# A change to a kernel

A Trainium2 kernel in raw Bass. Each change is traced through the code before it is run; then its result is given, and at the end why.

## The inputs

From the reference program:

~~~python
kernel_name = 'mk_prb_d4_jaxref_r8_578ae8'
~~~

The reference program's inputs, by name, type and shape:

~~~text
L0_attn_x: float32 [8, 512, 128]
L0_attn_Wq: float32 [128, 128]
L0_attn_bq: float32 [128]
L0_attn_Wk: float32 [128, 128]
L0_attn_bk: float32 [128]
L0_attn_Wv: float32 [128, 128]
L0_attn_bv: float32 [128]
L0_attn_temperature: float32 [16, 1, 1]
L0_ffn_w_gate: int32 [384, 128]
L0_ffn_w_up: int32 [384, 128]
L0_ffn_w_down: int32 [128, 384]
L1_attn_Wq: float32 [128, 128]
L1_attn_bq: float32 [128]
L1_attn_Wk: float32 [128, 128]
L1_attn_bk: float32 [128]
L1_attn_Wv: float32 [128, 128]
L1_attn_bv: float32 [128]
L1_attn_Wo: float32 [128, 128]
L1_attn_bo: float32 [128]
L1_ffn_r1_w: float32 [64, 134]
L1_ffn_r1_b: float32 [64]
L1_ffn_r2_w: float32 [32, 64]
L1_ffn_w_up: float32 [32, 512, 128]
L1_ffn_w_down: float32 [32, 128, 256]
L1_ffn_a_up: float32 [16, 256, 128]
L1_ffn_a_down: float32 [16, 128, 128]
L2_attn_Wq: float32 [128, 128]
L2_attn_Wk: float32 [128, 128]
L2_attn_Wv: float32 [128, 128]
L2_attn_Wm1: float32 [32, 128]
L2_attn_bm1: float32 [32]
L2_attn_Wm2: float32 [16, 32]
L2_attn_bm2: float32 [16]
L2_attn_Wproj: float32 [128, 128]
L2_attn_Wfc: float32 [512, 128]
L2_attn_Wcp: float32 [128, 512]
L2_ffn_w_g: float32 [8, 128]
L2_ffn_c_fc: float32 [8, 128, 512]
L2_ffn_c_proj: float32 [8, 512, 128]
L3_attn_Wq: float32 [128, 128]
L3_attn_Wk: float32 [128, 128]
L3_attn_Wv: float32 [128, 128]
L3_attn_Wb: float32 [128, 4]
L3_attn_conv_q_w: float32 [128, 4]
L3_attn_conv_k_w: float32 [128, 4]
L3_attn_conv_v_w: float32 [128, 4]
L3_attn_ms_w3: float32 [128, 3]
L3_attn_ms_w15: float32 [128, 15]
L3_attn_ms_w31: float32 [128, 31]
L3_attn_kernel_mix_w: float32 [96, 32]
L3_attn_channel_mixer_w: float32 [128, 128]
L3_attn_fusion_w1: float32 [140, 256]
L3_attn_fusion_b1: float32 [256]
L3_attn_fusion_w2: float32 [256, 12]
L3_attn_fusion_b2: float32 [12]
L3_attn_o_norm_w: float32 [32]
L3_attn_Wo: float32 [128, 128]
L3_ffn_v_first: float32 [4, 256, 128]
L3_ffn_capital_shares: float32 [3]
L3_ffn_ln1_w: float32 [128]
L3_ffn_ln1_b: float32 [128]
L3_ffn_ln2_w: float32 [128]
L3_ffn_ln2_b: float32 [128]
L3_ffn_Wr: float32 [128, 128]
L3_ffn_Wv: float32 [128, 128]
L3_ffn_Wo: float32 [128, 128]
L3_ffn_Ws: float32 [128, 128]
L3_ffn_K_rwkv: float32 [2, 128, 512]
L3_ffn_V_rwkv: float32 [2, 512, 128]
L3_ffn_conf_rwkv: float32 [2, 128]
L3_ffn_W1: float32 [128, 128]
L3_ffn_W2: float32 [128, 128]
L3_ffn_W3: float32 [128, 128]
L3_ffn_conf_trans: float32 [128]
L3_ffn_w_diff: float32 [128]
L3_ffn_W_aff: float32 [128, 3]
L3_ffn_W_bridge: float32 [128, 128]
~~~

## The kernel

This version passes the check below. Parts that the changes do not touch are left out, as marked.

~~~python
from contextlib import ExitStack
import numpy as np
import concourse.bass as bass
from concourse import mybir
F32 = mybir.dt.float32
I32 = mybir.dt.int32
U32 = mybir.dt.uint32
BF16 = mybir.dt.bfloat16
ALU = mybir.AluOpType
ACT = mybir.ActivationFunctionType
AX = mybir.AxisListType
NB, T, C = 8, 512, 128
R = T // 128
NTOK = NB * T
H0 = 16
HD = C // H0
# ... lines 17 to 20 left out
    def sb(self, name, shape, dt=F32):
        return self.ctx.enter_context(self.nc.sbuf_tensor(name, shape, dt))
    def ps(self, name, shape, dt=F32):
        return self.ctx.enter_context(self.nc.psum_tensor(name, shape, dt))
    def sem(self, name):
        self.sems.append(self.nc.alloc_semaphore(name))
        return self.sems[-1]
# ... lines 28 to 31 left out
def layer_norm(nc, g, tag, src, dst, dst_T, scale=1.0, bias=None):
    ctx = ExitStack()
    with ctx:
# ... lines 35 to 41 left out
        X = src[:].rearrange("p b r c -> p (b r) c")
        XN = dst[:].rearrange("p b r c -> p (b r) c")
        def bc(v):
            return v[:].unsqueeze(2).broadcast_to([128, NB * R, C])
        with nc.Block() as block:
            @block.vector
            def _(v):
                v.tensor_reduce(mean[:], X, AX.X, ALU.add)
# ... lines 50 to 56 left out
                v.tensor_reduce(rstd[:], square[:], AX.X, ALU.add)
# ... lines 58 to 60 left out
                v.reciprocal(mean[:], rstd[:])
# ... lines 62 to 64 left out
            def _(a):
                a.wait_ge(var_ready, 1)
                a.activation(rstd[:], rstd[:], ACT.Sqrt).then_inc(std_ready, 1)
                for b in range(NB):
                    a.wait_ge(turned, b + 1)
                    a.activation(dst_T[:, b].rearrange("c (p r) -> c r p", r=R),
                                 ps[:, b % 2].rearrange("c (r p) -> c r p", r=R), ACT.Identity, scale=scale,
                                 bias=0.0 if bias is None else bias).then_inc(copied, 1)
            @block.tensor
            def _(pe):
                pe.wait_ge(xn_ready, 1)
                for b in range(NB):
                    if b >= 2:
                        pe.wait_ge(copied, b - 1)
                    for r in range(R):
                        m = pe.transpose(ps[:, b % 2, r * 128:(r + 1) * 128], dst[:, b, r, :], g.ident[:])
                    m.then_inc(turned, 1)
TERMS = 6
LEFT_PART = (0, 0, 1, 0, 2, 1)
RIGHT_PART = (0, 1, 0, 2, 0, 1)
def split_parts(v, x, rest, parts):
    v.tensor_copy(parts[0], x)
    v.drain()
    v.tensor_tensor(rest, x, parts[0], ALU.subtract)
    v.drain()
    v.tensor_copy(parts[1], rest)
    v.drain()
    v.tensor_tensor(rest, rest, parts[1], ALU.subtract)
    v.drain()
    return v.tensor_copy(parts[2], rest)
def load_heads(sp, rows, dst, b, half, order, sem):
# ... lines 96 to 107 stand in the diff
            Wq, Wk, Wv = (k1.sb(f"a0_w{n}", [C, C]) for n in "qkv")
            bkv = k1.sb("a0_bkv", [128, 2, C])
            bq = k1.sb("a0_bq", [C, 1])
            temp = k1.sb("a0_temp", [128, 1])
            xb = k1.sb("a0_xb", [C, 2, T])
            KV = k1.sb("a0_KV", [128, 2, 2 * T])
            rest = k1.sb("a0_rest", [128, 2 * T])
            parts = k1.sb("a0_parts", [128, 2, 3, 2 * T], BF16)
# ... lines 116 to 121 stand in the diff
                    for t, src in ((Wq[:], w["L0_attn_Wq"]), (Wk[:], w["L0_attn_Wk"]), (Wv[:], w["L0_attn_Wv"]),
                                   (bkv[:, 0], w["L0_attn_bk"].unsqueeze(0).broadcast_to([128, C])),
                                   (bkv[:, 1], w["L0_attn_bv"].unsqueeze(0).broadcast_to([128, C])),
                                   (bq[:], w["L0_attn_bq"].unsqueeze(1)),
                                   (temp[:], w["L0_temp_rows"])):
                        sp.dma_start(t, src).then_inc(S["loaded"], 16)
# ... lines 128 to 138 stand in the diff
                    for s in range(2):
                        pool.tensor_copy(xb[:, s], g.XT[:, s]).then_inc(S["xb_ready"], 1)
                    with pool.Fori(0, NB // 2 - 1) as i:
                        for s in range(2):
                            pool.wait_ge(S["kv_read"], i * 2 + s + 1)
# ... lines 144 to 150 stand in the diff
                    pe.wait_ge(S["loaded"], 7 * 16)
                    with pe.Fori(0, NB // 2) as i:
                        for s in range(2):
                            pe.wait_ge(S["xb_ready"], i * 2 + s + 1)
                            xr = xb[:, s].rearrange("c (p r) -> c r p", r=R)
                            for n, W in enumerate((Wk, Wv)):
                                for r in range(R):
                                    pe.matmul(ps[s][:, n, r * C:(r + 1) * C], xr[:, r], W[:], start=True, stop=True)
                            pe.matmul(ps[s][:, 2], Wq[:], xb[:, s], start=True, stop=True).then_inc(S["projected"], 1)
                @block.scalar
                def _(a):
                    a.wait_ge(S["loaded"], 7 * 16)
                    with a.Fori(0, NB // 2) as i:
                        for s in range(2):
                            b = i * 2 + s
                            a.wait_ge(S["projected"], b + 1)
                            a.activation(QT[:, b], ps[s][:, 2].rearrange("c (p r) -> c r p", r=R), ACT.Identity,
                                         bias=bq[:]).then_inc(S["q_read"], 1)
                @block.vector
                def _(v):
                    v.wait_ge(S["loaded"], 7 * 16)
                    with v.Fori(0, NB // 2) as i:
                        for s in range(2):
                            b = i * 2 + s
                            v.drain()
                            v.wait_ge(S["projected"], b + 1)
                            for n in range(2):
                                m = v.tensor_tensor(KV[:, s, n * T:(n + 1) * T].rearrange("p (r c) -> p r c", r=R),
                                                ps[s][:, n].rearrange("p (r c) -> p r c", r=R),
                                                bkv[:, n].unsqueeze(1).broadcast_to([128, R, C]), ALU.add)
                            m.then_inc(S["kv_read"], 1)
                            v.drain()
                            v.tensor_scalar(KV[:, s, 0:T], KV[:, s, 0:T], temp[:], None, ALU.mult)
                            v.drain()
# ... lines 185 to 290 stand in the diff
    with ctx:
        k = Core(nc, ctx)
        wi = [k.sb(f"f0_wi{n}", [C, NH * 128], I32) for n in range(3)]
        wf = [k.sb(f"f0_wf{n}", [C, NH * 128]) for n in range(3)]
        sig = k.sb("f0_sig", [128, T])
        Hd = k.sb("f0_H", [128, NH, T])
        ps_g = k.ps("f0_g", [128, NH, T])
        ps_u = k.ps("f0_u", [128, NH, T])
        ps_o = k.ps("f0_o", [128, T])
        S = {n: g.sem(f"f0_{n}") for n in ("loaded", "weights", "gu", "sig", "h", "out", "added")}
        with nc.Block() as block:
            @block.sync
            def _(sp):
                for t, n in zip(wi, ("L0_wgT", "L0_wuT", "L0_wdT")):
                    sp.dma_start(t[:], w[n]).then_inc(S["loaded"], 16)
            @block.vector
            def _(v):
                v.wait_ge(S["loaded"], 48)
                for n in range(3):
                    v.tensor_copy(wf[n][:], wi[n][:])
# ... lines 311 to 314 left out
                with v.Fori(0, NB) as b:
# ... lines 316 to 323 left out
                    v.tensor_tensor(xb, xb, ps_o[:], ALU.add)
# ... lines 325 to 334 left out
            def _(pe):
                pe.wait_ge(S["weights"], 1)
                with pe.Fori(0, NB) as b:
# ... lines 338 to 342 left out
                    for r in range(R):
                        for m_ in range(NH):
                            m = pe.matmul(ps_o[:, r * C:(r + 1) * C], Hd[:, m_].rearrange("h (p r) -> h r p", r=R)[:, r],
                                          wf[2][:, m_ * 128:(m_ + 1) * 128], start=(m_ == 0), stop=(m_ == NH - 1))
                    m.then_inc(S["out"], 1)
def attention1(nc, g, w):
    SCALE = float(1.0 / np.sqrt(HD))
    HH = H0 // 2
    VW = 9 * HD
    KR = HD * TERMS
    VF = 656
    ctx = ExitStack()
    with ctx:
        k = Core(nc, ctx)
        rows_q, rows_k = (nc.dram_tensor(f"a1_rows_{n}", (NB, 3, 2, 64, T), BF16, kind="Internal").ap() for n in "qk")
        v_rows = nc.dram_tensor("a1_v_rows", (NB, 128, R, C), F32, kind="Internal").ap()
        max_rows = nc.dram_tensor("a1_max_rows", (3, H0 * R // 2, 128), BF16, kind="Internal").ap()
        c1 = ExitStack()
        with c1:
# ... lines 362 to 367 left out
            QK = k1.sb("a1_QK", [128, 2 * T])
            t2 = k1.sb("a1_t2", [128, 2 * T])
            parts = k1.sb("a1_parts", [128, 2, 3, 2 * T], BF16)
# ... lines 371 to 375 left out
            spilled = [g.sem(f"a1p_spilled{i}") for i in range(2)]
            with nc.Block() as block:
                @block.sync
                def _(sp):
                    for t, src in ((W, w["L1_W"]), (bqk, w["L1_bqk"]),
                                   (bv, w["L1_attn_bv"].unsqueeze(0).broadcast_to([128, C])), (trig, w["rope"])):
                        sp.dma_start(t[:], src).then_inc(S["loaded"], 16)
                    with sp.Fori(0, NB // 2) as i:
                        for s in range(2):
                            b = i * 2 + s
                            sp.wait_ge(S["parts_ready"], b + 1)
                            for n, rows in enumerate((rows_q, rows_k)):
                                sp.dma_start(rows[b].rearrange("t u p s -> (u p) t s"),
                                             parts[:, s, :, n * T:(n + 1) * T]).then_inc(spilled[s], 16)
                            sp.dma_start(v_rows[b], Vb[:, s]).then_inc(spilled[s], 16)
                    for s in range(2):
                        sp.wait_ge(spilled[s], NB // 2 * 48)
                @block.gpsimd
                def _(pool):
# ... lines 395 to 397 left out
                    with pool.Fori(0, NB // 2 - 1) as i:
# ... lines 399 to 401 left out
                        for s in range(2):
                            pool.wait_ge(spilled[s], i * 48 + 48)
# ... lines 404 to 424 left out
                def _(v):
                    v.wait_ge(S["loaded"], 4 * 16)
                    with v.Fori(0, NB // 2) as i:
                        for s in range(2):
# ... lines 429 to 440 left out
                            v.tensor_tensor(Vb[:, s], ps_v[s][:].rearrange("p (r c) -> p r c", r=R),
                                            bv[:].unsqueeze(1).broadcast_to([128, R, C]), ALU.add
                                            ).then_inc(S["v_read"], 1)
                            v.drain()
                            split_parts(v, QK[:], t2[:], [parts[:, s, n] for n in range(3)]
# ... lines 446 to 450 left out
        Qh, Kh = (k.sb(f"a1_{n}h", [128, H0, T], BF16) for n in "QK")
        Vb = k.sb("a1_V", [128, R, C])
        V1 = k.sb("a1_V1", [128, R, 2, VF])
        nmax = [k.sb(f"a1_nmax{i}", [128, HH, R]) for i in range(2)]
# ... lines 455 to 457 left out
        NE = 6
        E = k.sb("a1_E", [128, NE, 2, T])
        OZ = k.sb("a1_OZ", [VW, 2, T])
        rZ = k.sb("a1_rZ", [64, T])
        ps_s = [k.ps(f"a1_scores{i}", [128, 2, T]) for i in range(2)]
        ps_f = k.ps("a1_first", [128, 2, T])
        ps_o = k.ps("a1_out", [128, T])
        ps_p = k.ps("a1_proj", [128, T])
        S = {n: g.sem(f"a1_{n}") for n in (
            "loaded", "zeroed", "v_loaded", "v_ready", "first_scores", "max_ready", "max_turned", "max_split",
            "max_spilled", "max_moved", "scores_ready", "exp_ready", "used", "sum_ready", "spread", "out_read",
            "y_ready", "y_read")}
        head_sem = [g.sem(f"a1_heads{i}") for i in range(2)]
        NU = H0 * 2
        NHU = NU // 2
# ... lines 473 to 475 left out
        def wait(eng, sem, b, n):
            value = b + n
            if not isinstance(value, int) or value > 0:
                eng.wait_ge(sem, value)
        def batches(eng, body):
            body(0, False, True)
            with eng.Fori(1, NB - 1) as b:
                body(b, True, True)
            body(NB - 1, True, False)
        with nc.Block() as block:
            @block.sync
            def _(sp):
                sp.dma_start(bo[:], w["L1_attn_bo"].unsqueeze(0).broadcast_to([128, C])).then_inc(S["loaded"], 16)
                sp.dma_start(Wo[:], w["L1_Wo"]).then_inc(S["loaded"], 16)
                sp.dma_start(sel[64:VW], w["sum_spread"]).then_inc(S["loaded"], 16)
                sp.wait_ge(S["zeroed"], 1)
                for n in range(3):
                    sp.dma_start(Kh[KR + n:KR + n + 1], w["ones_row"]).then_inc(S["loaded"], 16)
                def load(b, half):
                    load_heads(sp, rows_q, Qh, b, half, LEFT_PART, head_sem[half])
                    load_heads(sp, rows_k, Kh, b, half, RIGHT_PART, head_sem[half])
                def max_to_rows(b, half):
# ... lines 498 to 501 left out
                    sp.dma_start(Qh[KR:KR + 3, 8 * half:8 * half + 8],
                                 max_rows.rearrange("n (h r) s -> n h (r s)", r=R)).then_inc(S["max_moved"], 16)
                load(0, 0)
                sp.dma_start(Vb[:], v_rows[0]).then_inc(S["v_loaded"], 16)
                load(0, 1)
                max_to_rows(0, 0)
                with sp.Fori(0, NB - 1) as b:
# ... lines 509 to 511 left out
                    sp.wait_ge(S["scores_ready"], b * NU + NHU)
                    load(b + 1, 0)
                    max_to_rows(b + 1, 0)
                    sp.wait_ge(S["scores_ready"], b * NU + NU)
                    load(b + 1, 1)
                max_to_rows(NB - 1, 1)
            @block.vector
            def _(v):
                v.memset(Qh[:], 0.0)
                v.memset(Kh[:], 0.0)
# ... lines 522 to 526 left out
                m.then_inc(S["zeroed"], 1)
                v.wait_ge(S["loaded"], NC_ * 16)
                def place_v(q):
                    for r in range(R):
                        m = v.tensor_copy(V1[:, r, q, 0:640].rearrange("p (h x) -> p h x", x=80)[:, :, 0:HD],
                                          Vb[:, r, 64 * q:64 * q + 64].rearrange("p (h i) -> p h i", i=HD))
                    m.then_inc(S["v_ready"], 1)
                def maxima(b, half):
                    for u in range(NHU):
                        h, rr = divmod(u, 2)
                        v.wait_ge(S["first_scores"], b * NU + half * NHU + u + 1)
                        v.tensor_reduce(nmax[half][:, h, 2 * rr:2 * rr + 2], ps_f[:], AX.X, ALU.max,
                                        negate=True).then_inc(S["max_ready"], 1)
# ... lines 540 to 544 left out
                def finish(b, half, more):
                    v.drain()
                    v.wait_ge(S["used"], b * NU + (half + 1) * NHU)
                    v.tensor_copy(OZ[:, half], ps_o[0:VW, :]).then_inc(S["sum_ready"], 1)
# ... lines 549 to 553 left out
                    v.reciprocal(rZ[:], ps_p[0:64, :])
                    v.drain()
                    v.tensor_tensor(OZ[0:64, half], OZ[0:64, half], rZ[:], ALU.mult).then_inc(S["out_read"], 1)
                def add_y(b):
                    v.wait_ge(S["y_ready"], b + 1)
                    xr = g.X[:, b]
                    v.tensor_tensor(xr, xr, ps_p[:].rearrange("p (r c) -> p r c", r=R), ALU.add).then_inc(S["y_read"], 1)
                    v.drain()
                    v.tensor_tensor(xr, xr, bo[:].unsqueeze(1).broadcast_to([128, R, C]), ALU.add)
# ... lines 563 to 566 left out
                def body(b, has_prev, has_next):
                    if has_prev:
                        add_y(b - 1)
                    maxima(b, 1)
                    finish(b, 0, has_next)
                    if has_next:
                        maxima(b + 1, 0)
                    finish(b, 1, has_next)
                    v.drain()
                batches(v, body)
                add_y(NB - 1)
            @block.scalar
            def _(a):
                def body(b, has_prev, has_next):
                    for u in range(NU):
                        a.wait_ge(S["scores_ready"], b * NU + u + 1)
                        wait(a, S["used"], b * NU, u - NE + 1)
                        a.activation(E[:, (u + 2 * (u // NHU)) % NE], ps_s[u % 2][:], ACT.Exp, scale=SCALE
                                     ).then_inc(S["exp_ready"], 1)
                batches(a, body)
            @block.tensor
            def _(pe):
                pe.wait_ge(S["loaded"], NC_ * 16)
                def first_scores(b, half, u):
                    h, rr = divmod(u, 2)
                    if u == 0:
                        pe.wait_ge(head_sem[half], b * (2 * TERMS * 16) + 2 * TERMS * 16)
                    wait(pe, S["max_ready"], b * NU, half * NHU + u)
                    for i in range(2):
                        r = 2 * rr + i
                        m = pe.matmul(ps_f[:, i], Qh[0:KR, half * HH + h, r * 128:(r + 1) * 128],
                                      Kh[0:KR, half * HH + h, :], start=True, stop=True)
                    m.then_inc(S["first_scores"], 1)
                def turn_max(b, half):
                    pe.wait_ge(S["max_ready"], b * NU + (half + 1) * NHU)
                    pe.matmul(ps_p[0:NM, 0:128], nmax[half][:].rearrange("p h r -> p (h r)"), g.ident[:],
                              start=True, stop=True).then_inc(S["max_turned"], 1)
                def scores(b, u):
                    h, rr = divmod(u, 2)
                    wait(pe, S["exp_ready"], b * NU, u - 1)
                    for i in range(2):
                        r = 2 * rr + i
                        m = pe.matmul(ps_s[u % 2][:, i], Kh[:, h, r * 128:(r + 1) * 128], Qh[:, h, :],
                                      start=True, stop=True)
                    m.then_inc(S["scores_ready"], 1)
                def outputs(b, u):
                    h, rr = divmod(u, 2)
                    q, hq = divmod(h, HH)
                    pe.wait_ge(S["exp_ready"], b * NU + u + 1)
                    if u % NHU == 0:
                        pe.wait_ge(S["v_ready"], b * 2 + q + 1)
                        wait(pe, S["sum_ready"], b * 2, q)
                    for i in range(2):
                        r = 2 * rr + i
                        m = pe.matmul(ps_o[0:VW, :], V1[:, r, q, hq * VW:(hq + 1) * VW],
                                      E[:, (u + 2 * (u // NHU)) % NE, i], start=(u % NHU == 0 and i == 0),
                                      stop=(u % NHU == NHU - 1 and i == 1))
                    m.then_inc(S["used"], 1)
# ... lines 625 to 639 left out
                def step(b, half, nb, nhalf, has_prev, has_next):
                    pe.wait_ge(S["max_moved"], b * 32 + half * 16 + 16)
                    for u in range(NHU + 2):
                        ahead = [2 * (u - FIRST_AT[0]), 2 * (u - FIRST_AT[0]) + 1] if has_next and u in FIRST_AT else []
                        if u < NHU:
                            scores(b, half * NHU + u)
# ... lines 646 to 662 left out
                def body(b, has_prev, has_next):
                    step(b, 0, b, 1, has_prev, True)
                    step(b, 1, b + 1, 0, has_prev, has_next)
                batches(pe, body)
                project(NB - 1)
def attention2(nc, g, w):
# ... lines 669 to 672 left out
    with ctx:
# ... lines 674 to 684 left out
        gate, keep, kv, state = (k.sb(f"a2_{n}", [128, 2, T]) for n in ("gate", "keep", "kv", "state"))
# ... lines 686 to 693 left out
        S = {n: g.sem(f"a2_{n}") for n in (
            "loaded", "hid_done", "hid_ready", "gate_done", "gate_ready", "k_done", "v_done", "q_done", "kv_ready",
            "state_ready", "summed", "yT_ready", "y_done", "y_ready", "ms_ready", "rms_ready", "yn_ready", "yn_turned",
            "ynT_ready", "fc_done", "fc_ready", "mlp_done", "mlp_read")}
        with nc.Block() as block:
# ... lines 699 to 753 left out
            def _(a):
                with a.Fori(0, NB) as b:
                    a.wait_ge(S["hid_done"], b + 1)
                    a.activation(hid[:], ps_t[0:32, :], ACT.Relu, bias=bm1[:]).then_inc(S["hid_ready"], 1)
# ... lines 758 to 778 left out
            def _(v):
                with v.Fori(0, NB) as b:
                    for t in range(NT):
# ... lines 782 to 786 left out
                        v.tensor_tensor(kv[:, s], kv[:, s], ps_v[:], ALU.mult).then_inc(S["kv_ready"], 1)
# ... lines 788 to 885 left out
def turn_rows(nc, g, tag, src, dst, E):
    ctx = ExitStack()
    with ctx:
# ... lines 889 to 892 left out
        with nc.Block() as block:
# ... lines 894 to 908 left out
            def _(a):
                with a.Fori(0, NB) as b:
                    a.wait_ge(turned, b + 1)
                    a.copy(dst[:, b].rearrange("e (p r) -> e r p", r=R),
                           ps[0:E, :].rearrange("e (r p) -> e r p", r=R)).then_inc(read, 1)
def ffn1(nc, g, w):
    NE, CAP = 32, int(1.25 * NTOK / 32)
    NS = NE * CAP
    HALF = CAP // 2
    ctx = ExitStack()
    with ctx:
# ... lines 920 to 933 left out
        with c1:
# ... lines 935 to 945 left out
            with nc.Block() as block:
# ... lines 947 to 985 left out
                def _(a):
# ... lines 987 to 990 left out
                    with a.Fori(0, NB) as b:
# ... lines 992 to 995 left out
                        a.activation(hT[:], ps_h[:], ACT.Gelu, bias=b1[:]).then_inc(S["h_ready"], 1)
# ... lines 997 to 1015 left out
        with c2:
# ... lines 1017 to 1020 left out
            with nc.Block() as block:
# ... lines 1022 to 1048 left out
                def _(a):
                    a.wait_ge(sub, 1)
                    a.activation(P[:], P[:], ACT.Exp).then_inc(ex, 1)
# ... lines 1052 to 1148 left out
        with c4:
# ... lines 1150 to 1165 left out
            with nc.Block() as block:
                @block.sync
                def _(sp):
                    rows = g.slots1.rearrange("(e p two) c -> e p two c", p=HALF, two=2)
                    def load(e, s):
                        sp.dma_start(xe[:, s], rows[e]).then_inc(loaded[s], 16)
                        sp.dma_start(up[:, s, 0:4], w["L1_up"][e]).then_inc(loaded[s], 16)
                        sp.dma_start(down[:, s, 0:2], w["L1_down"][e]).then_inc(loaded[s], 16)
# ... lines 1174 to 1246 left out
def ffn2(nc, g, w):
    NE, CAP = 8, int(1.25 * NTOK * 2 / 8)
# ... lines 1249 to 1251 left out
    with ctx:
# ... lines 1253 to 1263 left out
        with c1:
# ... lines 1265 to 1268 left out
            S = {n: g.sem(f"f2_{n}") for n in ("loaded", "xb_ready", "logits", "gap_ready", "exp_ready")}
            with nc.Block() as block:
                @block.sync
                def _(sp):
                    sp.dma_start(wg[:], w["L2_wg"]).then_inc(S["loaded"], 16)
                    sp.dma_start(rev[:], w["rev32"][:, 32 - NE:32]).then_inc(S["loaded"], 16)
                @block.vector
                def _(v):
# ... lines 1277 to 1284 left out
                    v.wait_ge(S["exp_ready"], 1)
# ... lines 1286 to 1293 left out
                def _(a):
                    a.wait_ge(S["gap_ready"], 1)
                    a.activation(q[:], q[:], ACT.Exp).then_inc(S["exp_ready"], 1)
# ... lines 1297 to 1353 left out
        with c4:
# ... lines 1355 to 1377 left out
            with nc.Block() as block:
                @block.sync
                def _(sp):
                    def load(t, s):
                        sp.dma_start(xe[:, s].rearrange("p h c -> p (h c)"), in_rows[t]).then_inc(xl[s], 16)
# ... lines 1383 to 1392 left out
                def _(pool):
                    def load(e, s):
                        pool.dma_start(up[:, s], w["L2_ffn_c_fc"][e]).then_inc(wl[s], 16)
                        pool.dma_start(down[:, s], w["L2_proj"][e]).then_inc(wl[s], 16)
# ... lines 1397 to 1473 left out
def ffn3(nc, g, w):
# ... lines 1475 to 1477 left out
    with ctx:
# ... lines 1479 to 1489 left out
        with c1:
            k1 = Core(nc, c1)
            rows = k1.sb("f3_rows", [128, NB, R, C])
# ... lines 1493 to 1495 left out
            ps_r, ps_v, ps_s, ps_2, ps_o = (k1.ps(f"f3_ps_{n}", [128, T]) for n in "rvs2o")
            S = {n: g.sem(f"f3_{n}") for n in ("loaded", "rvs_done", "r_ready", "st_ready", "s2_done", "sg_ready",
                                               "p_ready", "o_done", "o_read")}
            with nc.Block() as block:
# ... lines 1500 to 1503 left out
                def _(pe):
                    pe.wait_ge(S["loaded"], 16)
                    with pe.Fori(0, NB) as b:
# ... lines 1507 to 1509 left out
                        pe.matmul(ps_s[:], W[:, 3], x, start=True, stop=True).then_inc(S["rvs_done"], 1)
# ... lines 1511 to 1519 left out
                def _(a):
                    with a.Fori(0, NB) as b:
                        a.wait_ge(S["rvs_done"], b + 1)
                        a.activation(rg[:], ps_r[:], ACT.Sigmoid).then_inc(S["r_ready"], 1)
                        a.copy(st[:], ps_s[:]).then_inc(S["st_ready"], 1)
# ... lines 1525 to 1647 left out
def attention3(nc, g, w):
    H, D, CH = 4, 32, 32
    NC = T // CH
# ... lines 1651 to 1654 left out
    with ctx:
# ... lines 1656 to 1659 left out
        spill = {n: nc.dram_tensor(f"a3_spill_{n}", (NB, 128, T), F32, kind="Internal").ap() for n in ("q", "k", "vb", "kb", "o")}
# ... lines 1661 to 1663 left out
        with c1:
# ... lines 1665 to 1680 left out
            spilled = [g.sem(f"a3a_spilled{i}") for i in range(2)]
            with nc.Block() as block:
                @block.sync
                def _(sp):
                    for t, n in ((W, "L3_Wqkvb"), (cw, "L3_cw"), (low, "L3_low"), (hm, "L3_hm"), (ones_h, "L3_ones_h")):
                        sp.dma_start(t[:], w[n]).then_inc(S["loaded"], 16)
                    with sp.Fori(0, NB) as b:
                        sp.wait_ge(S["k_ready"], b + 1)
                        for n, src in (("q", y[:, 0]), ("k", y[:, 1]), ("vb", vb[:]), ("kb", kb[:])):
                            sp.dma_start(spill[n][b], src).then_inc(spilled[0], 16)
                        sp.wait_ge(S["A_ready"], b + 1)
                        sp.dma_start(mats.rearrange("(b g p) c h e -> b (p c) g (h e)", b=NB, p=4)[b], A[:]
                                     ).then_inc(spilled[1], 16)
                    sp.wait_ge(spilled[0], NB * 64)
                    sp.wait_ge(spilled[1], NB * 16)
# ... lines 1696 to 1713 left out
                def _(a):
                    with a.Fori(0, NB) as b:
# ... lines 1716 to 1724 left out
                        a.activation(nrm[:], ps_n[:], ACT.Sqrt, bias=small[:]).then_inc(S["roots_ready"], 1)
# ... lines 1726 to 1768 left out
                def _(pool):
                    pool.sem_inc(S["free"], 1)
                    with pool.Fori(0, NB) as b:
                        pool.wait_ge(spilled[0], b * 64 + 64)
                        pool.wait_ge(spilled[1], b * 16 + 16)
# ... lines 1774 to 1815 left out
        with c3:
# ... lines 1817 to 1831 left out
            ps_c, ps_k, ps_o = (k3.ps(f"a3_ps_{n}", [128, NC, D]) for n in "cko")
            S = {n: g.sem(f"a3c_{n}") for n in ("const", "loaded", "used", "big_ready", "u_done", "u_ready", "w_done",
                                                "l_done", "w_read", "l_read", "wS_done", "u2_ready", "kU_done",
                                                "S_ready", "o_done", "oT_ready", "stored", "oT_free")}
            with nc.Block() as block:
                @block.sync
                def _(sp):
                    sp.dma_start(incl[:], w["L3_incl"]).then_inc(S["const"], 16)
                    def load(b):
                        for t, n in ((q, "q"), (kk, "k"), (vb, "vb"), (kb, "kb")):
                            sp.dma_start(t[:], spill[n][b]).then_inc(S["loaded"], 16)
                        for h in range(H):
                            sp.dma_start(inv[32 * h:32 * h + 32], invs[b, h].rearrange("n c e -> c n e")
                                         ).then_inc(S["loaded"], 16)
# ... lines 1846 to 1939 left out
        with c4:
# ... lines 1941 to 1961 left out
            ps_s, ps_y = k4.ps("a3_ps_s", [C, T]), k4.ps("a3_ps_y", [128, T])
# ... lines 1963 to 1965 left out
            with nc.Block() as block:
# ... lines 1967 to 1975 left out
                def _(pe):
# ... lines 1977 to 2002 left out
                    def norm_sums(b):
                        pe.wait_ge(S["sq_ready"], b + 1)
                        pe.matmul(ps_s[:], ones_h[:], o2[:], start=True, stop=True).then_inc(S["s_done"], 1)
# ... lines 2006 to 2024 left out
                def _(a):
                    with a.Fori(0, NB) as b:
# ... lines 2027 to 2033 left out
                        a.activation(lg[:], lg[:], ACT.Exp).then_inc(S["exp_ready"], 1)
                        a.wait_ge(S["s_done"], b + 1)
                        a.activation(o2[:], ps_s[:], ACT.Sqrt, scale=1.0 / D, bias=eps[:]).then_inc(S["root_ready"], 1)
                        a.wait_ge(S["o_ready"], b + 1)
                @block.vector
                def _(v):
# ... lines 2040 to 2057 left out
                    with v.Fori(0, NB) as b:
# ... lines 2059 to 2072 left out
                        v.wait_ge(S["exp_ready"], b + 1)
# ... lines 2074 to 2094 left out
def build(nc, w, out):
    ctx = ExitStack()
    with ctx:
        g = Core(nc, ctx)
        g.X = g.sb("X", [128, NB, R, C])
# ... lines 2100 to 2102 left out
        g.slots1 = nc.dram_tensor("slots1", (5120, C), F32, kind="Internal").ap()
# ... lines 2104 to 2106 left out
        zeroed = g.sem("zeroed")
# ... lines 2108 to 2110 left out
        with nc.Block() as block:
            @block.vector
            def _(v):
                v.memset(zeros[:], 0.0).then_inc(zeroed, 1)
            @block.sync
            def _(sp):
                sp.wait_ge(zeroed, 1)
                for rows in (g.slots1, g.slots2):
                    flat = rows.rearrange("(p n) c -> p (n c)", p=128)
                    for i in range(flat.shape[1] // 1280):
                        sp.dma_start(flat[:, i * 1280:(i + 1) * 1280], zeros[:]).then_inc(zeroed, 16)
                sp.wait_ge(zeroed, 1 + 16 * 12)
# ... lines 2123 to 2149 left out
def layout(inputs):
# ... lines 2151 to 2187 left out
    part = np.arange(128)
# ... lines 2189 to 2243 left out
~~~

## The check

Each version is built for the chip and then run in the instruction-level simulator with its race detector on. The run must end, and the outputs must be finite and agree with the reference within bounds. A version can fail by a data race, a semaphore race, a deadlock, NaN or inf, wrong values, a read of memory that it has not written, or a refusal by the build. The simulator fills memory that was never written with NaN and refuses most reads of bytes that still belong to an earlier tile. The race detector takes semaphore waits and drains, with what follows from them, as order. Queue order serves between TensorE's matmuls and transposes, except in the row-tile case below; on another engine it does not order a compute instruction's write after an earlier compute instruction's read, whatever the distance. It also counts as data races, when nothing orders them, two engines on one PSUM bank and 32-partition quadrant, reads included; two matmuls from different row tiles of one tiling mode into one bank and quadrant; and two Pool instructions in which different Q7 cores both read or both write the same 16 partitions, the cores being counted from each operand's start partition. A wait on an engine's compute instruction covers its earlier compute instructions. Most reads of SBUF or PSUM bytes last written under another tensor's name are refused, padding included.

## Change 1, to the kernel above

~~~diff
--- before.py
+++ after.py
@@ -96,12 +96,24 @@
     for t in range(TERMS):
         sp.dma_start(dst[HD * t:HD * t + HD, 8 * half:8 * half + 8],
                      rows[b, order[t], half].rearrange("(h i) s -> i h s", i=HD)).then_inc(sem, 16)
+LEFT_COPIES = ((0, 0, 3), (1, 3, 2), (2, 5, 1))
+RIGHT_RUNS = ((0, 0, 3), (0, 3, 2), (0, 5, 1))
+def spill_left(sp, rows, parts, sem):
+    for part, t, n in LEFT_COPIES:
+        sp.dma_start(rows[:, t:t + n], parts[:, part].unsqueeze(1).broadcast_to([128, n, T])).then_inc(sem, 16)
+def spill_right(sp, rows, parts, sem):
+    for part, t, n in RIGHT_RUNS:
+        sp.dma_start(rows[:, t:t + n], parts[:, part:part + n]).then_inc(sem, 16)
+def load_rows(eng, rows, dst, sem):
+    for x in range(2):
+        eng.dma_start(dst[64 * x:64 * x + HD * TERMS],
+                      rows.rearrange("(x p d) t s -> x (d t) p s", x=2, d=HD)[x]).then_inc(sem, 16)
 def attention0(nc, g, w):
     ctx = ExitStack()
     with ctx:
         k = Core(nc, ctx)
         QT = k.sb("a0_QT", [C, NB, R, 128])
-        rows_k, rows_v = (nc.dram_tensor(f"a0_rows_{n}", (NB, 3, 2, 64, T), BF16, kind="Internal").ap() for n in "kv")
+        rows_k, rows_v = (nc.dram_tensor(f"a0_rows_{n}", (NB, 128, TERMS, T), BF16, kind="Internal").ap() for n in "kv")
         c1 = ExitStack()
         with c1:
             k1 = Core(nc, c1)
@@ -116,6 +128,7 @@
             ps = [k1.ps(f"a0_proj{i}", [128, 3, T]) for i in range(2)]
             S = {n: g.sem(f"a0p_{n}") for n in ("loaded", "xb_ready", "projected", "kv_read", "q_read", "parts_ready", "free")}
             spilled = [g.sem(f"a0p_spilled{i}") for i in range(2)]
+            NSP = 2 * 3 * 16
             with nc.Block() as block:
                 @block.sync
                 def _(sp):
@@ -128,11 +141,10 @@
                     with sp.Fori(0, NB // 2) as i:
                         for s in range(2):
                             sp.wait_ge(S["parts_ready"], i * 2 + s + 1)
-                            for n, rows in enumerate((rows_k, rows_v)):
-                                sp.dma_start(rows[i * 2 + s].rearrange("t u p s -> (u p) t s"),
-                                             parts[:, s, :, n * T:(n + 1) * T]).then_inc(spilled[s], 16)
+                            spill_left(sp, rows_k[i * 2 + s], parts[:, s, :, 0:T], spilled[s])
+                            spill_right(sp, rows_v[i * 2 + s], parts[:, s, :, T:2 * T], spilled[s])
                     for s in range(2):
-                        sp.wait_ge(spilled[s], NB * 16)
+                        sp.wait_ge(spilled[s], NB // 2 * NSP)
                 @block.gpsimd
                 def _(pool):
                     pool.sem_inc(S["free"], 2)
@@ -144,7 +156,7 @@
                             pool.wait_ge(S["q_read"], i * 2 + s + 1)
                             pool.tensor_copy(xb[:, s], g.XT[:, i * 2 + s + 2]).then_inc(S["xb_ready"], 1)
                         for s in range(2):
-                            pool.wait_ge(spilled[s], i * 32 + 32)
+                            pool.wait_ge(spilled[s], i * NSP + NSP)
                             pool.sem_inc(S["free"], 1)
                 @block.tensor
                 def _(pe):
@@ -185,106 +197,128 @@
                             v.wait_ge(S["free"], b + 1)
                             split_parts(v, KV[:, s], rest[:], [parts[:, s, n] for n in range(3)]
                                         ).then_inc(S["parts_ready"], 1)
-        NU = H0 * 2
-        NE = 6
-        LAG = 3
-        Kh, Vh = (k.sb(f"a0_{n}h", [128, H0, T], BF16) for n in "KV")
-        QS = k.sb("a0_QS", [C, R, H0 * 136])
+        NU = H0 * R // 2
+        NRD = NU // 4
+        NE = 12
+        KR = HD * TERMS
+        Kh, Vh = (k.sb(f"a0_{n}h", [128, 2, 8, T], BF16) for n in "KV")
+        QS = k.sb("a0_QS", [C, R, 4 * 128])
         E = k.sb("a0_E", [128, NE, 2, T])
-        nmax, Z, rZ = (k.sb(f"a0_{n}", [128, H0, R]) for n in ("nmax", "Z", "rZ"))
+        nmax, Z, rZ = (k.sb(f"a0_{n}", [128, 2, 2, 2, 2]) for n in ("nmax", "Z", "rZ"))
         ps_s = [k.ps(f"a0_scores{i}", [128, 2, T]) for i in range(3)]
         ps_o = [k.ps(f"a0_out{i}", [128, T]) for i in range(2)]
         S = {n: g.sem(f"a0_{n}") for n in (
-            "zeroed", "scores_ready", "max_ready", "exp_ready", "scale_ready", "used")}
-        head_sem = [g.sem(f"a0_heads{i}") for i in range(2)]
+            "zeroed", "scores_ready", "max_ready", "exp_ready", "scale_ready", "used", "added")}
+        rows_sem = [g.sem(f"a0_rows{i}") for i in range(2)]
+        def unit(u):
+            rd, n = divmod(u, 4)
+            i, rr = divmod(rd, 2)
+            r1, q = divmod(n, 2)
+            return rd, i, 2 * rr + r1, r1, q
+        def batches(eng, body):
+            body(0, 0, False)
+            body(1, 1, True)
+            with eng.Fori(1, NB // 2) as i:
+                for s in range(2):
+                    body(i * 2 + s, s, True)
         with nc.Block() as block:
             @block.sync
             def _(sp):
-                sp.wait_ge(S["zeroed"], 1)
-                def load(b, half):
-                    load_heads(sp, rows_k, Kh, b, half, LEFT_PART, head_sem[half])
-                    load_heads(sp, rows_v, Vh, b, half, RIGHT_PART, head_sem[half])
+                def load(b, s):
+                    load_rows(sp, rows_k[b], Kh[:, s], rows_sem[s])
+                    load_rows(sp, rows_v[b], Vh[:, s], rows_sem[s])
                 load(0, 0)
-                load(0, 1)
-                with sp.Fori(0, NB - 1) as b:
-                    for half in range(2):
-                        sp.wait_ge(S["scores_ready"], b * NU + (half + 1) * (NU // 2))
-                        load(b + 1, half)
+                load(1, 1)
+                with sp.Fori(0, NB // 2 - 1) as i:
+                    for s in range(2):
+                        sp.wait_ge(S["scores_ready"], (i * 2 + s) * NU + NU)
+                        load(i * 2 + s + 2, s)
             @block.vector
             def _(v):
-                v.memset(Kh[:], 0.0)
-                v.memset(Vh[:], 0.0)
+                v.memset(QS[:], 0.0)
                 v.drain()
-                v.memset(QS[:], 0.0).then_inc(S["zeroed"], 1)
-                with v.Fori(0, NB // 2) as i:
-                    for s in range(2):
-                        b = i * 2 + s
-                        v.drain()
-                        def row_max(u):
-                            h, half = divmod(u, 2)
-                            v.wait_ge(S["scores_ready"], b * NU + u + 1)
-                            v.tensor_reduce(nmax[:, h, 2 * half:2 * half + 2], ps_s[u % 3][:], AX.X, ALU.max,
-                                            negate=True).then_inc(S["max_ready"], 1)
-                        def scale_q(u):
-                            h, half = divmod(u, 2)
-                            rr = slice(2 * half, 2 * half + 2)
-                            v.wait_ge(S["exp_ready"], b * NU + u + 1)
-                            v.reciprocal(rZ[:, h, rr], Z[:, h, rr])
-                            v.drain()
-                            qs = QS[:].rearrange("c r (h x) -> c r h x", x=136)[:, rr, h, 0:HD]
-                            v.tensor_tensor(qs, QT[:, b, rr, HD * h:HD * h + HD],
-                                            rZ[:, h, rr].unsqueeze(2).broadcast_to([C, 2, HD]),
-                                            ALU.mult).then_inc(S["scale_ready"], 1)
-                        for u in range(NU + 2):
-                            if u < NU:
-                                row_max(u)
-                            if u >= 2:
-                                scale_q(u - 2)
-                        v.wait_ge(S["used"], b * NU + NU)
-                        xr = g.X[:, b].rearrange("p r c -> p (r c)")
-                        v.tensor_tensor(xr, xr, ps_o[s][:], ALU.add)
+                def row_max(b, u):
+                    rd, i, r, r1, q = unit(u)
+                    v.wait_ge(S["scores_ready"], b * NU + u + 1)
+                    v.tensor_reduce(nmax[:, rd % 2, r1, :, q], ps_s[u % 3][:], AX.X, ALU.max,
+                                    negate=True).then_inc(S["max_ready"], 1)
+                def scale_q(b, rd):
+                    i, rr = divmod(rd, 2)
+                    v.wait_ge(S["exp_ready"], b * NU + rd * 4 + 4)
+                    v.reciprocal(rZ[:, rd % 2], Z[:, rd % 2])
+                    v.drain()
+                    qs = QS[:, 2 * rr:2 * rr + 2].rearrange("c r (j y) -> c r j y", j=4)[:, :, :, 40 * i:40 * i + HD]
+                    qt = QT[:, b, 2 * rr:2 * rr + 2].rearrange("c r (j y) -> c r j y", j=4)[:, :, :, HD * i:HD * i + HD]
+                    v.tensor_tensor(qs, qt, rZ[:, rd % 2].rearrange("c r x q -> c r (x q)").unsqueeze(3).broadcast_to(
+                        [C, 2, 4, HD]), ALU.mult).then_inc(S["scale_ready"], 1)
+                def add_out(b, s):
+                    v.wait_ge(S["used"], b * NRD + NRD)
+                    xr = g.X[:, b].rearrange("p r c -> p (r c)")
+                    v.tensor_tensor(xr, xr, ps_o[s][:], ALU.add).then_inc(S["added"], 1)
+                def body(b, s, has_prev):
+                    for u in range(NU):
+                        row_max(b, u)
+                        if u == 2 and has_prev:
+                            scale_q(b - 1, NRD - 1)
+                        if u % 4 == 2 and u > 4:
+                            scale_q(b, u // 4 - 1)
+                        if u == 9 and has_prev:
+                            add_out(b - 1, 1 - s)
+                batches(v, body)
+                scale_q(NB - 1, NRD - 1)
+                add_out(NB - 1, 1)
             @block.scalar
             def _(a):
-                with a.Fori(0, NB) as b:
+                def body(b, s, has_prev):
                     for u in range(NU):
-                        h, half = divmod(u, 2)
+                        rd, i, r, r1, q = unit(u)
                         a.wait_ge(S["max_ready"], b * NU + u + 1)
-                        if u >= NE:
-                            a.wait_ge(S["used"], b * NU + u - NE + 1)
-                        for i in range(2):
-                            r = 2 * half + i
-                            m = a.activation(E[:, u % NE, i], ps_s[u % 3][:, i], ACT.Exp, bias=nmax[:, h, r:r + 1],
-                                             accum_out=Z[:, h, r:r + 1])
+                        if u % 4 == 0 and (has_prev or rd >= 3):
+                            a.wait_ge(S["used"], b * NRD + rd - 2)
+                        for x in range(2):
+                            m = a.activation(E[:, (u + (8 if s else 0)) % NE, x], ps_s[u % 3][:, x], ACT.Exp,
+                                             bias=nmax[:, rd % 2, r1, x, q:q + 1], accum_out=Z[:, rd % 2, r1, x, q:q + 1])
                         m.then_inc(S["exp_ready"], 1)
+                batches(a, body)
             @block.tensor
             def _(pe):
-                with pe.Fori(0, NB // 2) as i:
-                    for s in range(2):
-                        b = i * 2 + s
-                        def scores(u):
-                            h, half = divmod(u, 2)
-                            if u % (NU // 2) == 0:
-                                pe.wait_ge(head_sem[u // (NU // 2)], b * (2 * TERMS * 16) + 2 * TERMS * 16)
-                            if u >= 3:
-                                pe.wait_ge(S["exp_ready"], b * NU + u - 2)
-                            for j in range(2):
-                                r = 2 * half + j
-                                m = pe.matmul(ps_s[u % 3][:, j], Kh[:, h, r * 128:(r + 1) * 128], Vh[:, h, :],
-                                              start=True, stop=True)
-                            m.then_inc(S["scores_ready"], 1)
-                        def outputs(u):
-                            h, half = divmod(u, 2)
-                            pe.wait_ge(S["scale_ready"], b * NU + u + 1)
-                            for j in range(2):
-                                r = 2 * half + j
-                                m = pe.matmul(ps_o[s][:], QS[:, r, h * 128:(h + 1) * 128], E[:, u % NE, j],
-                                              start=(u == 0 and j == 0), stop=(u == NU - 1 and j == 1))
-                            m.then_inc(S["used"], 1)
-                        for u in range(NU + LAG):
-                            if u < NU:
-                                scores(u)
-                            if u >= LAG:
-                                outputs(u - LAG)
+                def scores(b, s, u, has_prev):
+                    rd, i, r, r1, q = unit(u)
+                    if u == 0:
+                        pe.wait_ge(rows_sem[s], (b - s) * 32 + 64)
+                    if has_prev or u >= 3:
+                        pe.wait_ge(S["exp_ready"], b * NU + u - 2)
+                    for x in range(2):
+                        m = pe.matmul(ps_s[u % 3][:, x], Kh[64 * x:64 * x + KR, s, i + 4 * q, r * 128:(r + 1) * 128],
+                                      Vh[64 * x:64 * x + KR, s, i + 4 * q, :], start=True, stop=True)
+                    m.then_inc(S["scores_ready"], 1)
+                def outputs(b, s, rd, r1):
+                    i, rr = divmod(rd, 2)
+                    r = 2 * rr + r1
+                    if r1 == 0:
+                        pe.wait_ge(S["scale_ready"], b * NRD + rd + 1)
+                    for j in range(4):
+                        x, q = divmod(j, 2)
+                        m = pe.matmul(ps_o[s][32 * j:32 * j + 32, :], QS[:, r, 128 * j + 32 * i:128 * j + 32 * i + 32],
+                                      E[:, (rd * 4 + r1 * 2 + q + (8 if s else 0)) % NE, x],
+                                      start=(i == 0 and r == 0), stop=(i == 3 and r == R - 1))
+                    if r1 == 1:
+                        m.then_inc(S["used"], 1)
+                def body(b, s, has_prev):
+                    for u in range(NU):
+                        scores(b, s, u, has_prev)
+                        rd = u // 4
+                        if u % 4 in (0, 2):
+                            if rd >= 2:
+                                if rd == 2 and u % 4 == 0 and has_prev:
+                                    pe.wait_ge(S["added"], b - 1)
+                                outputs(b, s, rd - 2, u % 4 // 2)
+                            elif has_prev:
+                                outputs(b - 1, 1 - s, NRD + rd - 2, u % 4 // 2)
+                batches(pe, body)
+                for rd in (NRD - 2, NRD - 1):
+                    for r1 in range(2):
+                        outputs(NB - 1, 1, rd, r1)
 def ffn0(nc, g, w):
     NH = 3
     ctx = ExitStack()
~~~

### Trace

1. Hunks in order.
   - New helpers `spill_left`, `spill_right` and `load_rows`. DRAM rows become `(NB, 128, TERMS, T)`.
   - Sync spill: six DMAs per batch on `spilled[s]`, with `NSP = 96`. The end wait is `NB // 2 * NSP`.
   - Pool: waits `i * NSP + NSP` before `free`.
   - Phase two constants and buffers: NU=32, NRD=8, NE=12, KR=48. `Kh`/`Vh` are [128,2,8,T], QS is [C,4,512], E has 12 slots, and `nmax`/`Z`/`rZ` are [128,2,2,2,2]. New semaphores are `added` and `rows_sem`.
   - Sync loads: whole batches, double buffered by s.
   - Vector: `row_max`, `scale_q` per round of four units, and `add_out` delayed into the next batch.
   - Scalar: the E slot is `(u + (8 if s else 0)) % NE`, with a `used` wait per round.
   - Tensor: scores from rows 0-47 and 64-111, outputs in 32-column tiles, two rounds late.

2. Do the six terms still pair up? Left copies give parts (0,0,0,1,1,2) and right runs give (0,1,2,0,1,0). The pairs are 00, 01, 02, 10, 11, 20. The old tuples give 00, 01, 10, 02, 20, 11. The set is the same.

3. Spill counts: 3+3 DMAs of 16 are 96 per batch on `spilled[s]`, and four batches per s give 384 = `NB // 2 * NSP`. Pool at i=0 waits for 96, the full sum of what is in flight, and only then raises `free`. The next `split_parts` into that s waits for `free`, so no later increment can fill the count.

4. Loads: `"(x p d) t s -> x (d t) p s"` has d stride 6T and t stride T, which merge to 48 rows for partitions 64x to 64x+47. The destination steps partitions in dim 0 only. Four DMAs make 64 per batch. PE waits `(b - s) * 32 + 64`: b=0 gives 64, b=2 gives 128, b=7 gives 256. A reload of s waits for `scores_ready` at b*32+32, which covers the last read of that half. Partitions 48-63 and 112-127 are never written, but the operands are `64 * x:64 * x + KR`, so they are never read.

5. Row tiles: x=0 and x=1 are different row tiles. Do they share a bank? `ps_s[u % 3][:, x]` is 2 KiB per x, so x=0 always has one bank and x=1 the other. Reuse three units later waits `exp_ready >= b*NU + u - 2`, which means unit u-3 is done. PSUM holds 6+2 = 8 banks. This is clean.

6. Head mapping: scores use head 8x+4q+i. With j=2x+q that is 4j+i, and `qt` takes columns 32j+8i, the same head. `qs` lands at 128j+40i, and the window starts at 128j+32i, so the offset is 8i and the output partition is 32j+8i = 8·head. It agrees with the old 136/128 spacing. Each quadrant j starts at i=0, r=0 and stops at i=3, r=3. Different quadrants of one bank do not clear each other.

7. `Z`, `rZ` and `nmax` with two rounds of depth: ACT in round rd+2 waits for `max_ready` of unit 4(rd+2). That `row_max` follows `scale_q(rd)`, issued at u=4(rd+1)+2, so the read of Z is covered. Prior round 7 is scaled at u=2, before round 1 begins at u=4. For `rZ`, the drain in `scale_q(rd+1)` separates the multiply of rd from the reciprocal of rd+2. For `nmax`, unit u's scores wait for exp u-3, so round rd's reads are over.

8. QS reuse: `scale_q(b, rd)` waits for exp of that round. ACT had waited for `used >= b*8+rd-2`, far past the same round of batch b-1. The memset is followed by a drain and precedes the first `scale_ready`.

9. ps_o: `add_out(b-1)` waits for `used >= b*8`, reached by PE at u=6 of b, and DVE asks for it at u=9. PE outputs of b begin at u=8 after `added >= b - 1`, so `add_out(b-2)` has finished with the same bank. No cycle appears. ACT in round 3 of b=0 waits for used 1, raised after PE u=10, before scores 12.

10. E slots. The ring is three rounds deep, guarded by `a.wait_ge(S["used"], b * NRD + rd - 2)`, which releases the slots of the round three back. Does the slot formula keep a three-round period across batches?
    - b=0: rounds 0..7 take groups 0,1,2,0,1,2,0,1. Round 7 has u=28..31, slots 4..7.
    - b=1 (s=1): u=0 gives slot 8, group 2, which follows on. Round 7 gives (28+8)%12 = 0, slots 0..3.
    - b=2 (s=0): u=0 gives slot 0, while continuity needs 64 % 12 = 4. Round 0 therefore takes slots 0..3, the ones just filled by batch 1, round 7.

11. Is batch 1, round 7 consumed before that overwrite? ACT at b=2, u=0 waits `used >= 16 + 0 - 2 = 14`, which is batch 1 through round 5. Round 7 is consumed by `outputs(b - 1, 1 - s, NRD + rd - 2, ...)` with rd=1, at PE u=4 and u=6 of b=2. It reads slots `(28 + r1*2 + q + 8) % 12` = 0..3. Before u=4's outputs PE has issued scores(4), which waits for `exp_ready >= 64 + 2`, so exp units 0 and 1 of batch 2 are already in slots 0 and 1. Before u=6's outputs, scores(6) waits for 68, so slots 2 and 3 are overwritten too.

12. Is this overwrite a race or an ordered one? The new write precedes the PE read by `exp_ready`, as in step 11. Against the old write: ACT u=0 of b=2 needs max 0, then scores(0), which waited for `exp_ready >= 62`, covering units 28 and 29. Units 2 and 3 reach back to exp counts 64 and 65, covering 30 and 31. The earlier PE reader of slots 0..3 was batch 1, round 4, inside used >= 14. Every access pair is ordered, so the detector has nothing here and the data is simply another batch's.

13. Size of the fault: for b=1, 3 and 5, heads 3, 7, 11, 15 with r=2, 3 multiply batch b's scaled Q by exponentials of the next batch's heads 0, 4, 8, 12 at r=0, 1. The exponentials are at most 1 and Z is at least about 1, so all is finite. The sum goes into `g.X` of three batches on 32 of 128 partitions, then through all later layers. Batch 7 has no successor and is right.

14. Remaining places: E grows to 48 KiB, QS shrinks from 34 to 8 KiB, and `Kh`/`Vh` stay at 16 KiB each, a net of about -2 KiB. `nmax[:, rd % 2, r1, :, q]` takes two values per partition, matching the reduce of [128,2,T]. Start partitions 0, 64 and 32j are legal tile positions.

15. Weighing: the synchronisation traced holds, and no illegal operand was found. The one fault is the E ring offset, which knows only s and not b, and restarts at slot 0 for b=2, 4, 6. It occurs on every schedule and is ordered, so the forecast is finite values that disagree with the reference. The remaining doubt is whether the tolerance could hide it.

Verdict before the run: it gives wrong values (chance of passing: 4 in 100).

### Result

The version produced NaN or inf.

~~~text
NonfiniteError: dt.float32@a0_scores0_set:[[1024, 128], [1, 512]]_acted has 19 nonfinite elements, 0.02899169921875%
~~~

## Trying a fix

The message reports 19 nonfinite elements, 0.02899 percent of 65,536, in an activation result from `a0_scores0`, its x=0 half. `ps_s[u % 3]` restarts each batch, but 32 units are no multiple of three: units 30 and 31 use buffers 0 and 1, as do the next units 0 and 1. The new `b * NU + u - 2` wait at u=0 covers exps only through unit 29. PE can replace unit 30's scores before its `Exp`, whose `nmax` then belongs to other scores, so the exponential can overflow. Units 0 and 1 must wait for exp 30 and 31; a three-buffer ring cannot continue across a two-batch loop body without an offset. The E ring has the same slip, found in step 10; sixteen slots divide 32 units.

~~~diff
--- before.py
+++ after.py
@@ -200,5 +200,5 @@
         NU = H0 * R // 2
         NRD = NU // 4
-        NE = 12
+        NE = 16
         KR = HD * TERMS
         Kh, Vh = (k.sb(f"a0_{n}h", [128, 2, 8, T], BF16) for n in "KV")
@@ -277,5 +277,5 @@
                             a.wait_ge(S["used"], b * NRD + rd - 2)
                         for x in range(2):
-                            m = a.activation(E[:, (u + (8 if s else 0)) % NE, x], ps_s[u % 3][:, x], ACT.Exp,
+                            m = a.activation(E[:, u % NE, x], ps_s[u % 3][:, x], ACT.Exp,
                                              bias=nmax[:, rd % 2, r1, x, q:q + 1], accum_out=Z[:, rd % 2, r1, x, q:q + 1])
                         m.then_inc(S["exp_ready"], 1)
@@ -288,5 +288,5 @@
                         pe.wait_ge(rows_sem[s], (b - s) * 32 + 64)
                     if has_prev or u >= 3:
-                        pe.wait_ge(S["exp_ready"], b * NU + u - 2)
+                        pe.wait_ge(S["exp_ready"], b * NU + (u - 1 if u < 2 else u - 2))
                     for x in range(2):
                         m = pe.matmul(ps_s[u % 3][:, x], Kh[64 * x:64 * x + KR, s, i + 4 * q, r * 128:(r + 1) * 128],
@@ -301,5 +301,5 @@
                         x, q = divmod(j, 2)
                         m = pe.matmul(ps_o[s][32 * j:32 * j + 32, :], QS[:, r, 128 * j + 32 * i:128 * j + 32 * i + 32],
-                                      E[:, (rd * 4 + r1 * 2 + q + (8 if s else 0)) % NE, x],
+                                      E[:, (rd * 4 + r1 * 2 + q) % NE, x],
                                       start=(i == 0 and r == 0), stop=(i == 3 and r == R - 1))
                     if r1 == 1:
~~~

Units 0 and 1 now wait for `b * 32 - 1` and `b * 32`, so exp 30 and 31 have read their buffers; those exps need no later PE work, so no cycle arises. E repeats every four rounds, and the unchanged `used` wait frees three-round-old slots, which is stricter than needed. E grows from 48 to 64 KiB per partition; the printed tensors leave room, though left-out allocations remain a risk. Another hidden fault is possible, but passing is likely. Chance of passing: 86 in 100.

The patched version passed the check.

The run confirms the two repairs together; neither was tested alone, so the E hunks are not proven by it, and the patched version was not run on a chip. The patch cures both seams: the `exp_ready` waits at units 0 and 1 are exactly those needed. The unchanged `used` wait could be `b * NRD + rd - 3` with four rounds of slots, so the added fourth round gives no further run-ahead, for 16 KiB more per partition.

## Why change 1 failed

A ring indexed by the unit within a batch keeps its reuse distance across batches only where its size divides the batch's units; elsewhere the waits must be checked to cover the slot's real last user, directly or by what they imply. Before the change, PE finished `outputs(NU - 1)` of a batch before scoring the next, and its `scale_ready` wait implied that the batch's last exps were done. Starting the next batch's scores ahead of those outputs took that protection away.

A chip is exposed too: the Trainium skill's page "PSUM — Partial Sum Buffer" says a TensorE write and a ScalarE or VectorE access to one bank and quadrant at the same time collide, and that colliding reads return wrong data.

The trace in hindsight. Step 5 went wrong. It takes "Reuse three units later" for granted and closes as clean. That holds inside a batch, but the distance across the seam was assumed, not computed. Step 12 even worked out that `scores(0)` waits for 62 at b=2, covering units 28 and 29, without asking about unit 30. Its claim that "Every access pair is ordered" concerns the E slots and says nothing of PSUM. Step 15 does not hold where it says that the synchronisation traced holds, that the E ring offset is the one fault, and that the values will be finite.

Steps 10 and 11 hold as arithmetic, but their fault cannot explain the message, since scores do not read E. Step 13's bound of 1 on the exponentials fails once scores and `nmax` belong to different units. The patched version lacks the E fault: with `NE = 16` and `u % NE`, 32 is two whole turns. That fault's effect on the outputs was not run alone.

To carry over. When a loop is pipelined across its seam, compute slot modulo ring size for the last units of one trip and the first of the next, for every ring, PSUM included. Then compare each wait value with the unit that really used the slot last.
